# A change to a kernel

A Trainium2 kernel in raw Bass. Each change is traced through the code before it is run; then its result is given, and at the end why.

## The inputs

From the reference program:

~~~python
kernel_name = 'mk_macaron_d1_jaxref_r8_4761d8'
_drawn_inputs = setup_inputs
def setup_inputs(seed: int=0):
    np.random.seed(seed)
    _w = jnp.asarray
    def _L0_attn_setup():
        import jax, jax.numpy as jnp
        import numpy as np
        B, S, D = (2, 256, 256)
        H = 16
        HD = D // H
        key = jax.random.key(seed)
        ks = jax.random.split(key, 6)
        s = 1.0 / np.sqrt(D)
        return {'inputs': jax.random.normal(ks[0], (B, S, D), dtype=jnp.float32), 'w_q': jax.random.normal(ks[1], (D, D), dtype=jnp.float32) * s, 'w_k': jax.random.normal(ks[2], (D, D), dtype=jnp.float32) * s, 'w_v': jax.random.normal(ks[3], (D, D), dtype=jnp.float32) * s, 'w_o': jax.random.normal(ks[4], (D, D), dtype=jnp.float32) * s, 'b_o': jax.random.normal(ks[5], (D,), dtype=jnp.float32) * 0.02}
    _L0_attn_in = _L0_attn_setup()
    def _L0_ffn_setup():
        import jax, jax.numpy as jnp
        import numpy as np
        NUM_EXPERTS = 8
        TOP_K = 2
        key = jax.random.key(seed)
        ks = jax.random.split(key, 5)
        B, L, D, H = (2, 256, 256, 512)
        return {'layer_input': jax.random.normal(ks[0], (B, L, D), jnp.float32), 'router_weight': jax.random.normal(ks[1], (NUM_EXPERTS, D), jnp.float32) * 0.02, 'w_in': jax.random.normal(ks[2], (NUM_EXPERTS, 2 * H, D), jnp.float32) * 0.02, 'w_out': jax.random.normal(ks[3], (NUM_EXPERTS, D, H), jnp.float32) * 0.02, 'bias': jax.random.normal(ks[4], (D,), jnp.float32) * 0.02}
    _L0_ffn_in = _L0_ffn_setup()
    _d = {'L0_attn_inputs': _L0_attn_in['inputs'], 'L0_attn_w_q': _L0_attn_in['w_q'], 'L0_attn_w_k': _L0_attn_in['w_k'], 'L0_attn_w_v': _L0_attn_in['w_v'], 'L0_attn_w_o': _L0_attn_in['w_o'], 'L0_attn_b_o': _L0_attn_in['b_o'], 'L0_ffn_router_weight': _L0_ffn_in['router_weight'], 'L0_ffn_w_in': _L0_ffn_in['w_in'], 'L0_ffn_w_out': _L0_ffn_in['w_out'], 'L0_ffn_bias': _L0_ffn_in['bias']}
    _x0 = _d['L0_attn_inputs']
    _d['L0_attn_inputs'] = jax.random.normal(jax.random.fold_in(jax.random.key(seed), 1), (4, 256, 256), dtype=_x0.dtype)
    del _x0
    return _d
def setup_inputs(seed=0):
    import zlib
    import numpy as np
    out = dict(_drawn_inputs(seed))
    spreads = {}
    factors = {'L0_attn_b_o': 2.732,
     'L0_ffn_router_weight': 3.912,
     'L0_ffn_w_in': 3.387,
     'L0_ffn_w_out': 3.394}
    for name, (base, spread) in spreads.items():
        noise = np.random.default_rng([zlib.crc32(name.encode()), seed]).standard_normal(out[name].shape)
        drawn = base * np.exp(spread * noise) if base else spread * noise
        out[name] = jnp.asarray(drawn.astype(out[name].dtype))
    for name, factor in factors.items():
        out[name] = (out[name] * factor).astype(out[name].dtype)
    return out
~~~

## The kernel

This version passes the check below. Parts that the changes do not touch are left out, as marked.

~~~python
from contextlib import ExitStack
import numpy as np
import concourse.bass as bass
from concourse import mybir
ALU = mybir.AluOpType
ACT = mybir.ActivationFunctionType
F32 = mybir.dt.float32
F16 = mybir.dt.float16
BF16 = mybir.dt.bfloat16
I32 = mybir.dt.int32
U32 = mybir.dt.uint32
F32R = mybir.dt.float32r
AX_X = mybir.AxisListType.X
P = 128
BATCH, SEQ, D = 4, 256, 256
T = BATCH * SEQ
TILES = T // P
DK = D // P
E, TOPK, H = 8, 2, 512
HK = H // P
HEADS, HD = 16, 16
HPC = P // HD
HPAIRS = HEADS // 2
CPAIRS = HPC // 2
SLAG = 2
BLOCKS = (TOPK * T + E * (P - 1)) // P
EVEN, ODD = (BLOCKS + 1) // 2, BLOCKS // 2
PAIRS = TOPK * TILES
NEG = -1.0e30
AHEAD = 4
PEELED = 3
LOOPED = (BLOCKS - 2 - PEELED) // 2
AFTER = PEELED + 2 * LOOPED
STAGES = 3
CONSTS = 19
KSLOTS = 2
P_SCALE = 2.0 ** 15
VBANK = (3, 4, 5, 6, 5, 6, 5, 6)
VALUES = {1: (0, 4), 2: (4, 6), 3: (6, 8)}
LBANK = 3
CHUNK_STEP = (0, 3)
SUM_STEP, OUT_STEP = 5, 6
TPAIRS = TILES // 2
EPS = 1e-5
def build(nc, x_in, wq_in, wk_in, wv_in, wo_in, bo_in, wr_in, win_in, wout_in, bias_in, out):
    with ExitStack() as ctx:
        def sb(name, shape, dt=F32):
            return ctx.enter_context(nc.sbuf_tensor(name, shape, dt))
        def sem(name):
            return ctx.enter_context(nc.semaphore(name))
        bank = [ctx.enter_context(nc.psum_tensor(f"bank{i}", [P, 512], F32)) for i in range(8)]
        xn_dram = nc.dram_tensor("xn_scratch", (T, D), F32, kind="Internal").ap()
        y_dram = nc.dram_tensor("y_scratch", (TOPK * T + BLOCKS * P, D), F32, kind="Internal").ap()
        w_hi = sb("w_hi", [P, E, DK, 2 * H], F32R)
        w_lo = sb("w_lo", [P, E, DK, 2 * H], F32R)
        with ExitStack() as room:
            def room_sb(name, shape, dt=F32):
                return room.enter_context(nc.sbuf_tensor(name, shape, dt))
            wq, wk, wv, wo = [room_sb(name, [P, DK, D]) for name in ("wq", "wk", "wv", "wo")]
            v = room_sb("v", [P, TILES, HEADS, 3 * HD], BF16)
            v_rest = [room_sb(f"v_rest{u}", [P, HEADS, HD]) for u in range(2)]
            with ExitStack() as inner_room:
                k_head = [inner_room.enter_context(nc.sbuf_tensor(f"k_head{u}", [P, 2, 2, SEQ], F32R)) for u in range(KSLOTS)]
            xnT_late = room_sb("xnT_late", [P, DK, T])
        w_out = sb("w_out", [P, E, HK, D])
        ctxT = wv
        xT_hi = [sb(f"xT_hi{u}", [P, DK, P], F32R) for u in range(2)]
        xT_lo = [sb(f"xT_lo{u}", [P, DK, P], F32R) for u in range(2)]
        q_hi, q_lo = xT_hi, xT_lo
        with ExitStack() as room:
            pT_hi = [room_sb(f"pT_hi{u}", [P, 3, P], F16) for u in range(4)]
            pT_lo = [room_sb(f"pT_lo{u}", [P, 3, P], F16) for u in range(4)]
            ctxv = room_sb("ctxv", [P, 2, HEADS, HD])
            room_sb("xnT_place", [P, DK, T])
            probs = [room_sb(f"probs{u}", [P, 2, 3, P]) for u in range(2)]
            k_hi = room_sb("k_hi", [P, DK, SEQ], F32R)
            k_lo = room_sb("k_lo", [P, DK, SEQ], F32R)
        with ExitStack() as room:
            room_sb("block_place", [P, 2 * 2 * D + 2 * H])
            gT_hi = room_sb("gT_hi", [P, HK, P], F32R)
            gT_lo = room_sb("gT_lo", [P, HK, P], F32R)
            wo_hi = [room_sb(f"wo_hi{u}", [P, HK, D], F32R) for u in range(2)]
            wo_lo = room_sb("wo_lo", [P, HK, D], F32R)
        arena = sb("arena", [P, 2560 + TOPK * TILES * D])
        def view(base, at, shape, dt=F32, names="abc"):
            words = int(np.prod(shape)) // (1 if dt in (F32, F32R) else 2)
            v = base[:, at:at + words]
            if dt != F32:
                v = v.bitcast(dt)
# ... lines 90 to 117 left out
        before = sb("before", [P, P], F16)
# ... lines 119 to 136 left out
        gap = sb("gap", [P, TILES])
        e1 = sb("e1", [P, TILES])
# ... lines 139 to 193 left out
        gathered = [sem(f"gathered{u}") for u in range(2)]
# ... lines 195 to 211 left out
        v_rest_ready = sem("v_rest_ready")
        v_second_ready = sem("v_second_ready")
        v_ready = sem("v_ready")
# ... lines 215 to 229 left out
        ctx_copied = sem("ctx_copied")
        ctx_summed = sem("ctx_summed")
        ctx_ready = sem("ctx_ready")
        ctxT_done = sem("ctxT_done")
# ... lines 234 to 238 left out
        def after_first(f, j, n):
            return f or not isinstance(j, int) or j >= n
        def reach(eng, signal, count):
            if not isinstance(count, int) or count > 0:
                eng.wait_ge(signal, count)
        def sweep(eng, step):
            step(0, False, True)
            with eng.Fori(1, BATCH) as b:
                step(b, True, True)
            step(BATCH, True, False)
        def bc(ap, axis, shape):
            return ap.unsqueeze(axis).to_broadcast(shape)
# ... lines 251 to 255 left out
        def _(sp):
            for i in range(TPAIRS):
                rows = slice(2 * i, 2 * i + 2)
                sp.dma_start(x[:, rows, :], x_rows[:, rows, :]).then_inc(x_loaded[i], 16)
            sp.dma_start(wr[:, :, :], wr_in.rearrange("(k p) e -> p k e", p=P)).then_inc(small_loaded, 16)
            sp.dma_start(bias_half[:, :], bias_in.partition_broadcast(P)).then_inc(small_loaded, 16)
            sp.dma_start(bo[:, :], bo_in.partition_broadcast(P)).then_inc(small_loaded, 16)
            def load_w_out(e):
                sp.dma_start(w_out[:, e, :, :], wout_in[e].rearrange("(k p) n -> p k n", p=P)).then_inc(wout_loaded[e], 16)
            def pass_on_w_out(f):
                for e in range(E):
                    sp.wait_ge(wout_loaded[e], 16 * (f + 1))
                    sp.sem_inc(wout_ready)
            def split(e):
                sp.wait_ge(w_hi_ready, e + 1)
                sp.wait_ge(w_lo_front, e + 1)
                sp.wait_ge(w_lo_back, e + 1)
            for e in range(E):
                if e >= STAGES:
                    split(e - STAGES)
                sp.dma_start(stage[e % STAGES][:, :, :], win_in[e].rearrange("(k p) n -> p k n", p=P))\
                    .then_inc(stage_loaded[e % STAGES], 16)
                if e == STAGES - 1:
                    for room in range(free_experts):
                        load_w_out(room)
            for e in range(E - STAGES, E):
                split(e)
                for room in range(stage_room[e % STAGES], stage_room[e % STAGES] + 2):
                    load_w_out(room)
            pass_on_w_out(0)
            for f in range(2):
                if f == 0:
                    sp.wait_ge(y_done, BLOCKS)
                    for dst, src in ((wq, wq_in), (wk, wk_in), (wv, wv_in), (wo, wo_in)):
                        sp.dma_start(dst[:, :, :], src.rearrange("(k p) n -> p k n", p=P)).then_inc(attn_w_loaded, 16)
                else:
                    sp.wait_ge(logits_done, 2)
                    for e in range(E):
                        load_w_out(e)
                    pass_on_w_out(1)
                sp.wait_ge(scattered[0], 16 * EVEN * (f + 1))
                sp.wait_ge(scattered[1], 16 * ODD * (f + 1))
                for i in range(TPAIRS):
                    for k in range(TOPK):
                        sp.dma_start(y_in[:, 2 * i:2 * i + 2, k, :], y_rows[:, k, 2 * i:2 * i + 2, :])\
                            .then_inc(y_loaded[i], 16)
            for i in range(0, TILES, 2):
                sp.wait_ge(x_added, TILES + i + 2)
                sp.dma_start(out_rows[:, i:i + 2, :], x[:, i:i + 2, :]).then_inc(out_stored, 16)
            sp.wait_ge(out_stored, 16 * TPAIRS)
        @block.gpsimd
        def _(pool):
            steps = [0]
            def then(ins):
                steps[0] += 1
                ins.then_inc(const_step, 1)
                pool.wait_ge(const_step, steps[0])
            def iota(t, pattern, base, mult):
                then(pool.iota(t, pattern, base=base, channel_multiplier=mult, allow_small_or_imprecise_dtypes=True))
            def select(t, pattern, base, mult, op, fill):
                then(pool.affine_select(out=t, in_=t, pattern=pattern, compare_op=op, fill=fill, base=base,
                                        channel_multiplier=mult))
            then(pool.memset(ident[:, :], 0.0))
# ... lines 319 to 333 left out
            then(pool.memset(head_mask[:, :], 1.0))
            select(head_mask[:, :], [[-HD, HPC]], 0, 1, ALU.is_ge, 0.0)
            select(head_mask[:, :], [[HD, HPC]], HD - 1, -1, ALU.is_ge, 0.0)
            assert steps[0] == CONSTS
            pool.wait_ge(small_loaded, 48)
            then(pool.tensor_scalar(bias_half[:, :], bias_half[:, :], 0.5, None, ALU.mult))
            def inverse_root(phase, first=0, pairs=1):
                pool.wait_ge(var_ready, TPAIRS * phase + first + pairs)
                some = slice(2 * first, 2 * (first + pairs))
                pool.tensor_tensor(rstd[:, some], var_eps[:, some], minus_half[:, some], ALU.pow).then_inc(rstd_ready, pairs)
            def split_back(e):
                pool.wait_ge(w_hi_ready, e + 1)
                pool.tensor_tensor(w_lo[:, e, 1, :], stage[e % STAGES][:, 1, :], w_hi[:, e, 1, :].bitcast(F32),
                                   ALU.subtract).then_inc(w_lo_back, 1)
            def add_bias(phase, b):
                pool.wait_ge(xn_ready, TILES * (phase + 1))
                pool.tensor_tensor(x[:, :, :], x[:, :, :], bc(b[:, :], 1, [P, TILES, D]), ALU.add)\
                    .then_inc(bias_added, 1)
            def gather(f, j):
                if f or j >= 2:
                    pool.wait_ge(xT_in_psum, f * BLOCKS + max(j - 1, 0))
                pool.indirect_dma_start(out=xb[j % 2][:, :], out_offset=None, in_=xn_dram,
                                        in_offset=bass.IndirectOffsetOnAxis(ap=gather_row[:, j:j + 1], axis=0))\
                    .then_inc(gathered[j % 2], 16)
            def scatter(f, j):
                pool.wait_ge(y_copied, f * BLOCKS + j + 1)
                pool.indirect_dma_start(out=y_dram, in_=y[j % 2][:, :], in_offset=None,
                                        out_offset=bass.IndirectOffsetOnAxis(ap=scatter_row[:, j:j + 1], axis=0))\
                    .then_inc(scattered[j % 2], 16)
            def add_rows(i):
                for t in (2 * i, 2 * i + 1):
                    pool.wait_ge(y_scaled, t + 1)
                    pool.tensor_tensor(y_in[:, t, 1, :], y_in[:, t, 1, :], x[:, t, :], ALU.add).then_inc(y_added, 1)
            def ffn(f):
                if f == 0:
                    for i in range(TPAIRS):
                        inverse_root(0, i)
                    for e in range(STAGES + 2):
                        split_back(e)
                pool.wait_ge(plan_ready, f + 1)
                pool.wait_ge(xn_stored, 16 * (f + 1))
                if f:
                    for i in range(TPAIRS):
                        pool.wait_ge(y_loaded[i], 16 * TOPK)
                for j in range(AHEAD):
                    if f == 0 and j == 2:
                        for e in range(STAGES + 2, E):
                            split_back(e)
                    gather(f, j)
                pool.wait_ge(scatter_ready, f + 1)
                for j in range(BLOCKS):
                    if j + AHEAD < BLOCKS:
                        gather(f, j + AHEAD)
                    scatter(f, j)
                    if j == 2:
                        add_bias(2 * f, bias_half)
# ... lines 390 to 397 left out
            def mask_keys(b, s):
                g = b * HPAIRS + (s - SLAG)
                p = (s - SLAG) % HPAIRS
                c = p // CPAIRS
                pool.wait_ge(qk_ready, (b * HPAIRS + (s - SLAG - p)) // HPAIRS * DK + c + 1 if isinstance(b, int)
                             else b * DK + (c + 1 - (DK if s < SLAG else 0)))
                reach(pool, head_scored, g + (1 - KSLOTS))
                for hh in range(2):
                    h = 2 * p + hh
                    for part, k in enumerate((k_hi, k_lo)):
                        ins = pool.tensor_tensor(k_head[s % KSLOTS][:, part, hh, :], k[:, c, :].bitcast(F32),
                                                 head_mask[:, h % HPC:h % HPC + 1].to_broadcast([P, SEQ]), ALU.mult)
                ins.then_inc(k_head_ready, 1)
            def step(b, old, new):
                for s in range(HPAIRS):
                    if old if s < SLAG else new:
                        mask_keys(b, s)
                    if s in VALUES and not old:
                        for t in range(*VALUES[s]):
                            pool.wait_ge(v_second_ready, t + 1)
                            pool.tensor_tensor(v[:, t, :, 2 * HD:3 * HD], v_rest[t % 2][:, :, :], v[:, t, :, HD:2 * HD],
                                               ALU.subtract).then_inc(v_ready, 1)
            sweep(pool, step)
            inverse_root(2, 0, TPAIRS - 1)
            inverse_root(2, TPAIRS - 1)
            ffn(1)
        @block.scalar
        def _(act):
            def turn_out(phase, pairs=range(TPAIRS)):
                to = xnT_late if phase == 2 else xnT
                for pair in pairs:
                    act.wait_ge(xnT_in_psum, 4 * phase + pair + 1)
                    if phase == 1:
                        act.wait_ge(x_added, 4)
                    act.activation(to[:, :, pair * 256:(pair + 1) * 256],
                                   bank[pair % 2][:, :].rearrange("p (k t) -> p k t", k=DK), ACT.Copy)\
                        .then_inc(xnT_ready, 1)
            def scale_rows(i):
                act.wait_ge(y_loaded[i], 16 * TOPK)
                for t in (2 * i, 2 * i + 1):
                    act.activation(y_in[:, t, 1, :], y_in[:, t, 1, :], ACT.Copy, scale=gate[:, 1, t:t + 1])\
                        .then_inc(y_scaled, 1)
            def split_front(e):
                act.wait_ge(stage_loaded[e % STAGES], 16 * (e // STAGES + 1))
                act.activation(w_hi[:, e, :, :], stage[e % STAGES][:, :, :], ACT.Copy).then_inc(w_hi_ready, 1)
            def copy_xT(f, j, u):
                act.wait_ge(xT_in_psum, f * BLOCKS + j + 1)
                if after_first(f, j, 2):
                    act.wait_ge(b_done, f * BLOCKS + j - 1)
                act.activation(xT_hi[u][:, :, :], bank[5][:, 0:D].rearrange("p (k t) -> p k t", k=DK), ACT.Copy)\
                    .then_inc(xT_hi_ready, 1)
            def silu(f, j, u):
                act.wait_ge(a_done, f * BLOCKS + j + 1)
                if after_first(f, j, 1):
                    act.wait_ge(g_done, f * BLOCKS + j)
                act.activation(sa[:, :], bank[u][:, :], ACT.Silu).then_inc(silu_done, 1)
            def copy_gT(f, j):
                act.wait_ge(gT_in_psum, f * BLOCKS + j + 1)
                if after_first(f, j, 1):
                    act.wait_ge(y_done, f * BLOCKS + j)
                act.activation(gT_hi[:, :, :], bank[4][:, :].rearrange("p (c t) -> p c t", c=HK), ACT.Copy)\
                    .then_inc(gT_hi_ready, 1)
            def split_out(f, j, u):
                e = act.value_load(block_expert[0:1, bass.ds(j, 1)], min_val=0, max_val=E - 1)
                act.wait_ge(wout_ready, E * 2 if f else e + 1)
                if after_first(f, j, 2):
                    act.wait_ge(y_done, f * BLOCKS + j - 1)
                act.activation(wo_hi[u][:, :, :], w_out[:, bass.ds(e, 1), :, :].rearrange("p o c d -> p (o c) d"), ACT.Copy)\
                    .then_inc(wo_hi_ready, 1)
            def copy_y(f, j, u, scatters_before):
                act.wait_ge(y_done, f * BLOCKS + j + 1)
                if not isinstance(scatters_before, int) or scatters_before:
                    act.wait_ge(scattered[u], scatters_before * 16)
                act.activation(y[u][:, :], bank[6][:, 0:D], ACT.Copy).then_inc(y_copied, 1)
            def ffn(f):
                if f == 0:
                    split_front(0)
                turn_out(2 * f, range(TPAIRS) if f == 0 else (TPAIRS - 1,))
                act.wait_ge(xn_ready, TILES * (2 * f + 1))
                act.dma_start(xn_rows, (xn_late if f else xn)[:, :, :]).then_inc(xn_stored, 16)
                if f == 0:
                    for e in range(1, E - 2):
                        split_front(e)
                act.wait_ge(gap_ready, f + 1)
                act.activation(e1[:, :], gap[:, :], ACT.Exp).then_inc(e1_ready, 1)
                if f == 0:
                    for e in range(E - 2, E):
                        split_front(e)
                base = (EVEN * f, ODD * f)
                copy_xT(f, 0, 0)
                silu(f, 0, 0)
                copy_xT(f, 1, 1)
                act.wait_ge(plan_ready, f + 1)
                split_out(f, 0, 0)
                def body(j, u, of_parity, silu_next=True, copy_next=True):
                    if silu_next:
                        silu(f, j + 1, 1 - u)
                    copy_gT(f, j)
                    if silu_next:
                        split_out(f, j + 1, 1 - u)
                    if copy_next:
                        copy_xT(f, j + 2, u)
                    copy_y(f, j, u, of_parity + base[u])
                for j in range(PEELED):
                    body(j, j % 2, j // 2)
                with act.Fori(0, LOOPED) as i:
                    for u in range(2):
                        body(i * 2 + (PEELED + u), (PEELED + u) % 2, i + (PEELED + u) // 2)
                for j in range(AFTER, BLOCKS):
                    body(j, j % 2, j // 2, j + 1 < BLOCKS, j + 2 < BLOCKS)
            ffn(0)
            for i in range(TPAIRS):
                scale_rows(i)
            turn_out(1)
            act.wait_ge(x_added, TILES)
            def chunk(b, c):
                act.wait_ge(qk_done, b * DK + (c + 1))
                reach(act, head_scored, b * HPAIRS + (CPAIRS * (c + 1) - HPAIRS))
                act.activation(q_hi[c][:, :, :], bank[7][:, 0:SEQ].rearrange("p (q t) -> p q t", q=2), ACT.Copy, scale=1.0 / SEQ ** 0.5)
                act.activation(k_hi[:, c, :], bank[7][:, SEQ:2 * SEQ], ACT.Copy).then_inc(qk_hi_ready, 1)
            def exps(b, s):
                g = b * HPAIRS + (s - SLAG)
                p, u = (s - SLAG) % HPAIRS, s % 2
                batch = b if s >= SLAG else b - 1
                act.wait_ge(tail_max_done, g + 1)
                reach(act, probsT_done, g * 2 - 2)
                for hh in range(2):
                    h = 2 * p + hh
                    act.activation(probs[u][:, hh, 1:3, :],
                                   bank[u][:, hh * SEQ:(hh + 1) * SEQ].rearrange("p (k t) -> p k t", k=2), ACT.Exp,
                                   bias=neg_max[u][:, 1, hh:hh + 1],
                                   accum_out=row_sum[:, bass.ds(batch, 1), 1, h:h + 1]).then_inc(tail_probs_ready, 1)
                act.wait_ge(head_max_done, g + 1)
                for hh in range(2):
                    h = 2 * p + hh
                    act.activation(probs[u][:, hh, 0, :], bank[2][:, P * hh:P * (hh + 1)], ACT.Exp,
                                   bias=neg_max[u][:, 0, hh:hh + 1],
                                   accum_out=row_sum[:, bass.ds(batch, 1), 0, h:h + 1]).then_inc(head_probs_ready, 1)
            def high(b, s):
                g = b * HPAIRS + (s - SLAG - 1)
                for hh in range(2):
                    act.wait_ge(probsT_done, g * 2 + (hh + 1))
                    reach(act, pv_done, g * 2 + (hh - 3))
                    act.activation(pT_hi[(s - 1) % 2 * 2 + hh][:, :, :],
                                   bank[3 + hh][:, 0:3 * P].rearrange("p (k t) -> p k t", k=3),
                                   ACT.Copy, scale=P_SCALE).then_inc(pT_hi_ready, 1)
            def step(b, old, new):
                for s in range(HPAIRS):
                    if new and s in CHUNK_STEP:
                        chunk(b, CHUNK_STEP.index(s))
                    if old and s == OUT_STEP:
                        act.wait_ge(ctxT_done, b)
                        act.activation(ctxT[:, :, :], bank[7][:, :].rearrange("p (k t) -> p k t", k=DK), ACT.Copy)\
                            .then_inc(ctxT_ready, 1)
                        if not new:
                            turn_out(2, range(TPAIRS - 1))
                    if old if s < SLAG else new:
                        exps(b, s)
                    if s in VALUES and not old:
                        first, last = VALUES[s]
                        for t in range(first, last + 1):
                            if t < last:
                                act.wait_ge(v_done, t + 1)
                                act.activation(v[:, t, :, 0:HD],
                                               bank[VBANK[t]][:, 0:D].rearrange("p (h d) -> p h d", h=HEADS),
                                               ACT.Copy).then_inc(v_first_ready, 1)
                            if t > first:
                                act.wait_ge(v_rest_ready, t)
                                act.activation(v[:, t - 1, :, HD:2 * HD], v_rest[(t - 1) % 2][:, :, :], ACT.Copy)\
                                    .then_inc(v_second_ready, 1)
                    if old and s == SUM_STEP - 1:
                        act.wait_ge(pv_done, b * HEADS)
                        for qt in range(2):
                            cv = bank[5 + qt][:, :].rearrange("p (h w) -> p h w", w=2 * HD)
                            act.activation(ctxv[:, qt, :, :], cv[:, :, HD:2 * HD], ACT.Copy, scale=1.0 / P_SCALE)\
                                .then_inc(ctx_copied, 1)
                    if old if s < SLAG + 1 else new:
                        high(b, s)
            sweep(act, step)
            ffn(1)
        @block.vector
        def _(dve):
            steps = [0]
            def then(ins):
                steps[0] += 1
                ins.then_inc(route_step, 1)
                dve.wait_ge(route_step, steps[0])
# ... lines 585 to 599 left out
            def normalise(phase, before=None):
                for i in range(TPAIRS + 1):
# ... lines 602 to 605 left out
                    if i >= 1:
                        scale(phase, i - 1)
            def split_low(e):
                dve.wait_ge(w_hi_ready, e + 1)
                dve.tensor_tensor(w_lo[:, e, 0, :], stage[e % STAGES][:, 0, :], w_hi[:, e, 0, :].bitcast(F32),
                                  ALU.subtract).then_inc(w_lo_front, 1)
            def route(f):
                te = [P, TILES, E]
                if f == 0:
                    split_low(0)
                    split_low(1)
                dve.wait_ge(logits_done, f + 1)
                logits = bank[LBANK][:, 0:TILES * E].rearrange("p (i e) -> p i e", e=E)
# ... lines 619 to 628 left out
                dve.tensor_tensor(chosen[:, :, :], choice[:, 0, :, :], choice[:, 1, :, :], ALU.add).then_inc(chosen_ready, 1)
                dve.tensor_tensor(gap[:, :], best[:, :, 1], best[:, :, 0], ALU.subtract).then_inc(gap_ready, 1)
                if f == 0:
                    split_low(2)
                dve.wait_ge(ranks_done, f + 1)
                then(dve.tensor_tensor(over_edge[:, :, :], bc(bank[6][:, 0:E], 2, [P, E, E]),
# ... lines 635 to 651 left out
                                  ALU.is_equal).then_inc(hot_ready, 1)
                then(dve.tensor_tensor(past[:, :, :], bc(end_block[:, :], 1, [P, BLOCKS, E]),
                                       bc(block_no[:, :], 2, [P, BLOCKS, E]), ALU.is_le))
                then(dve.tensor_reduce(block_expert_f[:, :], past[:, :, :], AX_X, ALU.add))
                then(dve.tensor_scalar(block_expert[:, :], block_expert_f[:, :], float(E - 1), None, ALU.min))
                if f == 0:
                    split_low(3)
                dve.wait_ge(pairs_done, f + 1)
                pair_of = bank[7][:, 0:BLOCKS]
                then(dve.tensor_scalar(pair_i[:, :], pair_of, 1.0, 1.0, ALU.max, ALU.subtract))
                dve.tensor_scalar(gather_row[:, :], pair_i[:, :], T - 1, None, ALU.bitwise_and).then_inc(plan_ready, 1)
                then(dve.scalar_tensor_tensor(empty[:, :], pair_of, 0.0, trash_id[:, :], ALU.is_equal, ALU.mult))
                dve.scalar_tensor_tensor(scatter_row[:, :], pair_of, 1.0, empty[:, :], ALU.subtract, ALU.add)\
                    .then_inc(scatter_ready, 1)
                if f == 0:
                    for e in range(4, E):
                        split_low(e)
                dve.wait_ge(e1_ready, f + 1)
                then(dve.tensor_scalar(den[:, :], e1[:, :], 1.0, None, ALU.add))
                then(dve.reciprocal(den[:, :], den[:, :]))
                then(dve.tensor_scalar(gate[:, 0, :], den[:, :], 0.5, None, ALU.mult))
                then(dve.tensor_tensor(gate[:, 1, :], gate[:, 0, :], e1[:, :], ALU.mult))
            def copy_xT_low(f, j, u):
                dve.wait_ge(xT_hi_ready, f * BLOCKS + j + 1)
                if after_first(f, j, 2):
                    dve.wait_ge(b_done, f * BLOCKS + j - 1)
                dve.tensor_tensor(xT_lo[u][:, :, :], bank[5][:, 0:D].rearrange("p (k t) -> p k t", k=DK),
                                  xT_hi[u][:, :, :].bitcast(F32), ALU.subtract).then_inc(xT_lo_ready, 1)
            def expert(j):
                return dve.value_load(block_expert[0:1, bass.ds(j, 1)], min_val=0, max_val=E - 1)
            def split_out_low(f, j, u, e):
# ... lines 683 to 687 left out
            def copy_gT_low(f, j):
                dve.wait_ge(gT_hi_ready, f * BLOCKS + j + 1)
                dve.tensor_tensor(gT_lo[:, :, :], bank[4][:, :].rearrange("p (c t) -> p c t", c=HK),
                                  gT_hi[:, :, :].bitcast(F32), ALU.subtract).then_inc(gT_lo_ready, 1)
            def gated(f, j, u):
                dve.wait_ge(b_done, f * BLOCKS + j + 1)
                dve.wait_ge(silu_done, f * BLOCKS + j + 1)
                if after_first(f, j, 1):
                    dve.wait_ge(gT_in_psum, f * BLOCKS + j)
                dve.tensor_tensor(g[:, :], sa[:, :], bank[2 + u][:, :], ALU.mult).then_inc(g_done, 1)
            def add_rows(f, i):
                dve.wait_ge(y_loaded[i], 16 * TOPK * (f + 1))
                tiles = (2 * i, 2 * i + 1)
                if f:
                    for t in tiles:
                        ins = dve.scalar_tensor_tensor(y_in[:, t, 1, :], y_in[:, t, 1, :], gate[:, 1, t:t + 1], x[:, t, :],
                                                       ALU.mult, ALU.add)
                    then(ins)
                for t in tiles:
                    if not f:
                        dve.wait_ge(y_added, t + 1)
                    dve.scalar_tensor_tensor(x[:, t, :], y_in[:, t, 0, :], gate[:, 0, t:t + 1], y_in[:, t, 1, :],
                                             ALU.mult, ALU.add).then_inc(x_added, 1)
                dve.wait_ge(x_added, TILES * f + 2 * i + 2)
            def ffn(f):
                route(f)
                copy_xT_low(f, 0, 0)
                copy_xT_low(f, 1, 1)
                first = expert(0)
                gated(f, 0, 0)
                split_out_low(f, 0, 0, first)
                def body(j, u, gate_next=True, copy_next=True):
                    if gate_next:
                        e = expert(j + 1)
                    copy_gT_low(f, j)
                    if copy_next:
                        copy_xT_low(f, j + 2, u)
                    if gate_next:
                        gated(f, j + 1, 1 - u)
                        split_out_low(f, j + 1, 1 - u, e)
                for j in range(PEELED):
                    body(j, j % 2)
                with dve.Fori(0, LOOPED) as i:
                    for u in range(2):
                        body(i * 2 + (PEELED + u), (PEELED + u) % 2)
                for j in range(AFTER, BLOCKS):
                    body(j, j % 2, j + 1 < BLOCKS, j + 2 < BLOCKS)
                dve.wait_ge(bias_added, 2 * f + 1)
# ... lines 736 to 739 left out
            def chunk(b, c):
                dve.wait_ge(qk_hi_ready, b * DK + (c + 1))
                dve.scalar_tensor_tensor(q_lo[c][:, :, :], bank[7][:, 0:SEQ].rearrange("p (q t) -> p q t", q=2),
                                         1.0 / SEQ ** 0.5, q_hi[c][:, :, :].bitcast(F32),
                                         ALU.mult, ALU.subtract)
                dve.tensor_tensor(k_lo[:, c, :], bank[7][:, SEQ:2 * SEQ], k_hi[:, c, :].bitcast(F32), ALU.subtract)\
                    .then_inc(qk_ready, 1)
            def maxima(b, s, tail):
                g = b * HPAIRS + (s - SLAG)
                u = s % 2
                if tail:
                    dve.wait_ge(tail_scored, g + 1)
                    reach(dve, tail_probs_ready, g * 2 - 2)
                    dve.tensor_reduce(neg_max[u][:, 1, :], bank[u][:, :].rearrange("p (h k) -> p h k", h=2),
                                      AX_X, ALU.max, negate=True).then_inc(tail_max_done, 1)
# ... lines 755 to 765 left out
            def add_up(b):
                sums = row_sum[:, bass.ds(b - 1, 1), :, :].rearrange("p o q h -> p (o q) h")
                dve.wait_ge(pv_done, b * HEADS)
                dve.reciprocal(inv_sum[:, :, :], sums).then_inc(inv_ready, 1)
                for qt in range(2):
                    cv = bank[5 + qt][:, :].rearrange("p (h w) -> p h w", w=2 * HD)
                    dve.wait_ge(ctx_copied, b * 2 + (qt - 1))
                    dve.scalar_tensor_tensor(ctxv[:, qt, :, :], cv[:, :, 0:HD], 1.0 / P_SCALE, ctxv[:, qt, :, :],
                                             ALU.mult, ALU.add).then_inc(ctx_summed, 1)
            def divide(b):
                dve.wait_ge(inv_ready, b)
                dve.wait_ge(ctx_summed, b * 2)
                for qt in range(2):
                    ins = dve.tensor_tensor(ctxv[:, qt, :, :], ctxv[:, qt, :, :],
                                            bc(inv_sum[:, qt, :], 2, [P, HEADS, HD]), ALU.mult)
                ins.then_inc(ctx_ready, 1)
            def add_attention(b):
                dve.wait_ge(o_done, b)
                rows = x[:, bass.ds(b * 2 - 2, 2), :]
                dve.tensor_tensor(rows, rows, bank[7][:, :].rearrange("p (q d) -> p q d", q=2), ALU.add)\
                    .then_inc(attn_added, 1)
# ... lines 787 to 799 left out
            def step(b, old, new):
                for s in range(HPAIRS):
                    if old and s == SUM_STEP:
                        add_up(b)
                    if old and s == OUT_STEP + 1:
                        add_attention(b)
                    if old if s < SLAG else new:
                        maxima(b, s, True)
                    if new and s in CHUNK_STEP:
                        chunk(b, CHUNK_STEP.index(s))
                    if old if s < SLAG else new:
                        maxima(b, s, False)
                    if s == SUM_STEP - 1 and not new:
                        sum_up(0, TPAIRS - 1)
                    if old and s == SUM_STEP:
                        divide(b)
                        if not new:
                            for i in range(TPAIRS - 1):
                                scale(2, i)
                    if old if s < SLAG + 2 else new:
                        low(b, s)
                    if s in VALUES and not old:
                        for t in range(*VALUES[s]):
                            dve.wait_ge(v_first_ready, t + 1)
                            reach(dve, v_ready, t - 1)
                            dve.tensor_tensor(v_rest[t % 2][:, :, :],
                                              bank[VBANK[t]][:, 0:D].rearrange("p (h d) -> p h d", h=HEADS),
                                              v[:, t, :, 0:HD], ALU.subtract).then_inc(v_rest_ready, 1)
                    if old and s == OUT_STEP + 1:
                        measure_batch(b)
            sweep(dve, step)
            sum_up(TPAIRS - 1, 1)
            scale(2, TPAIRS - 1)
            ffn(1)
            for i in range(TPAIRS):
                add_rows(1, i)
        @block.tensor
        def _(pe):
            def turn(phase, pairs=range(TPAIRS)):
                source = xn_late if phase == 2 else xn
                for pair in pairs:
# ... lines 841 to 849 left out
            def score_experts(f, pairs):
                source = xnT_late if f else xnT
                for pair in pairs:
                    pe.wait_ge(xnT_ready, 8 * f + pair + 1)
                    for i in (2 * pair, 2 * pair + 1):
                        for k in range(DK):
                            last = pe.matmul(bank[LBANK][:, i * E:(i + 1) * E], source[:, k, i * P:(i + 1) * P], wr[:, k, :],
                                             start=(k == 0), stop=(k == DK - 1))
                    if pair == TPAIRS - 1:
                        last.then_inc(logits_done, 1)
            def route(f):
                pe.wait_ge(chosen_ready, f + 1)
                flat = chosen[:, :, :].rearrange("p i e -> p (i e)")
                pe.matmul(bank[4][:, 0:TILES * E], before[:, :], flat, start=True, stop=False, skip_group_check=True)
                for i in range(TILES - 1):
                    left = TILES - 1 - i
                    pe.matmul(bank[4][:, (i + 1) * E:TILES * E].rearrange("p (i e) -> p i e", e=E), ones[:, :],
                              bc(chosen[:, i, :], 1, [P, left, E]), start=False, stop=(left == 1), skip_group_check=True)
                for i in range(TILES):
                    last = pe.matmul(bank[6][:, 0:E], ones[:, :], chosen[:, i, :], start=(i == 0), stop=(i == TILES - 1))
                last.then_inc(ranks_done, 1)
                pe.wait_ge(hot_ready, f + 1)
                for q in range(PAIRS):
                    last = pe.matmul(bank[7][:, 0:BLOCKS], row_hot[:, q, :], blk_pair[:, q, :], start=(q == 0),
                                     stop=(q == PAIRS - 1))
                last.then_inc(pairs_done, 1)
            def turn_block(f, j, u, gathers):
                pe.wait_ge(gathered[u], gathers * 16)
                if after_first(f, j, 1):
                    pe.wait_ge(xT_lo_ready, f * BLOCKS + j)
# ... lines 880 to 882 left out
            def expert(j):
                return pe.value_load(block_expert[0:1, bass.ds(j, 1)], min_val=0, max_val=E - 1)
# ... lines 885 to 920 left out
            def ffn(f):
                if f == 0:
                    for pair in range(TPAIRS):
                        turn(0, (pair,))
                        if pair == 0:
                            pe.wait_ge(small_loaded, 48)
                        else:
                            score_experts(0, (pair - 1,))
                else:
                    turn(2, (TPAIRS - 1,))
                score_experts(f, (TPAIRS - 1,))
                route(f)
                pe.wait_ge(plan_ready, f + 1)
                base = (EVEN * f, ODD * f)
                turn_block(f, 0, 0, base[0] + 1)
                first = expert(0)
                project(f, 0, 0, 0, first)
                project(f, 0, 0, 1, first)
                second = expert(1)
                turn_block(f, 1, 1, base[1] + 1)
                project(f, 1, 1, 0, second)
                turn_gated(f, 0, 0)
                project(f, 1, 1, 1, second)
                def body(j, u, of_parity, gated_next=True, block_next=True):
                    if block_next:
                        e = expert(j + 2)
                        turn_block(f, j + 2, u, of_parity + (base[u] + 2))
                    combine(f, j, u)
                    if block_next:
                        project(f, j + 2, u, 0, e)
                    if gated_next:
                        turn_gated(f, j + 1, 1 - u)
                    if block_next:
                        project(f, j + 2, u, 1, e)
                for j in range(PEELED):
                    body(j, j % 2, j // 2)
                with pe.Fori(0, LOOPED) as i:
                    for u in range(2):
                        body(i * 2 + (PEELED + u), (PEELED + u) % 2, i + (PEELED + u) // 2)
                for j in range(AFTER, BLOCKS):
                    body(j, j % 2, j // 2, j + 1 < BLOCKS, j + 2 < BLOCKS)
# ... lines 962 to 966 left out
            def chunk(b, c):
                reach(pe, qk_ready, b * DK + c)
                for w, to in ((wq, 0), (wk, SEQ)):
                    for k in range(DK):
                        last = pe.matmul(bank[7][:, to:to + SEQ], w[:, k, c * P:(c + 1) * P], xnT[:, k, bass.ds(b * SEQ, SEQ)],
                                         start=(k == 0), stop=(k == DK - 1))
                last.then_inc(qk_done, 1)
            def values(first, last):
                for t in range(first, last):
                    reach(pe, v_rest_ready, t - 1 if t >= 4 else 0)
                    for k in range(DK):
                        last = pe.matmul(bank[VBANK[t]][:, 0:D], xnT[:, k, t * P:(t + 1) * P], wv[:, k, :],
                                         start=(k == 0), stop=(k == DK - 1))
                    last.then_inc(v_done, 1)
            def scores(b, s, tail):
                g = b * HPAIRS + (s - SLAG)
                c, u = (s - SLAG) % HPAIRS // CPAIRS, s % 2
                keys = k_head[s % KSLOTS]
                mask = bc(neg_mask[:, :], 1, [P, 2, P])
                if tail:
                    pe.wait_ge(k_head_ready, g + 1)
                    reach(pe, tail_probs_ready, g * 2 - 2)
                    to = bank[u][:, :].rearrange("p (h k) -> p h k", h=2)
                else:
                    reach(pe, head_probs_ready, g * 2)
                    to = bank[2][:, 0:2 * P].rearrange("p (h k) -> p h k", h=2)
                width = SEQ if tail else P
                for n, (q, part) in enumerate(((q_hi[c], 0), (q_hi[c], 1), (q_lo[c], 0))):
                    pe.matmul(to, q[:, 1 if tail else 0, :], keys[:, part, :, 0:width], start=(n == 0), stop=False)
                pe.matmul(to[:, :, width - P:width], ident_b[:, :], mask, start=False, stop=True)\
                    .then_inc(tail_scored if tail else head_scored, 1)
            def turn_probs(b, s):
                g = b * HPAIRS + (s - SLAG - 2)
                for hh in range(2):
                    pe.wait_ge(head_probs_ready, g * 2 + (hh + 1))
                    reach(pe, pT_lo_ready, g * 2 + (hh - 1))
                    for i in range(3):
                        last = pe.transpose(bank[3 + hh][:, i * P:(i + 1) * P], probs[s % 2][:, hh, i, :], ident[:, :])
                    last.then_inc(probsT_done, 1)
            def weigh(b, s):
                g = b * HPAIRS + (s - SLAG - 3)
                ago = s < SLAG + 3
                for hh in range(2):
                    h = 2 * ((s - SLAG - 3) % HPAIRS) + hh
                    u = (s - 1) % 2 * 2 + hh
                    pe.wait_ge(pT_lo_ready, g * 2 + (hh + 1))
                    both, second = slice(2 * HD * h, 2 * HD * (h + 1)), slice(2 * HD * h + HD, 2 * HD * (h + 1))
                    for i, (qt, kt) in enumerate(((0, 0), (1, 0), (1, 1))):
                        rows = v[:, bass.ds(b * 2 + (kt - 2 * ago), 1), h, :]
                        to = bank[5 + qt]
                        pe.matmul(to[:, both], pT_hi[u][:, i, :], rows[:, :, 0:2 * HD], start=(kt == 0), stop=False)
                        pe.matmul(to[:, second], pT_hi[u][:, i, :], rows[:, :, 2 * HD:3 * HD], start=False, stop=False)
                        last = pe.matmul(to[:, both], pT_lo[u][:, i, :], rows[:, :, 0:2 * HD], start=False, stop=(kt == qt))
                    last.then_inc(pv_done, 1)
            def turn_context(b, new):
# ... lines 1022 to 1029 left out
            def project_out(b):
                pe.wait_ge(ctxT_ready, b)
                for qt in range(2):
                    for c in range(DK):
                        last = pe.matmul(bank[7][:, qt * D:(qt + 1) * D], ctxT[:, c, qt * P:(qt + 1) * P], wo[:, c, :],
                                         start=(c == 0), stop=(c == DK - 1))
                last.then_inc(o_done, 1)
            def step(b, old, new):
                for s in range(HPAIRS):
                    if old and s == OUT_STEP:
                        turn_context(b, new)
                    if old if s < SLAG else new:
                        scores(b, s, True)
                    if old if s < SLAG + 2 else new:
                        if not old and s == SLAG + 2:
                            pe.wait_ge(v_rest_ready, TILES)
                        turn_probs(b, s)
                    if new and s in CHUNK_STEP:
                        chunk(b, CHUNK_STEP.index(s))
                    if old if s < SLAG else new:
                        scores(b, s, False)
                    if old if s < SLAG + 3 else new:
                        if s == SLAG + 3:
                            pe.wait_ge(*((ctx_summed, b * 2) if old else (v_ready, TILES)))
                        weigh(b, s)
                    if s in VALUES and not old:
                        values(*VALUES[s])
                    if old and s == OUT_STEP:
                        if not new:
                            turn(2, range(TPAIRS - 1))
                        project_out(b)
                        if not new:
                            score_experts(1, range(TPAIRS - 1))
                if old and new:
                    pe.wait_ge(attn_added, b)
            sweep(pe, step)
            ffn(1)
def kernel(**inputs):
    import concourse.bacc as bacc
    from concourse.bass_utils import run_bass_kernel_spmd
    def lay(name, turned=False):
        a = np.asarray(inputs[name])
        return np.ascontiguousarray(np.swapaxes(a, -1, -2) if turned else a)
    arrays = {
        "x": lay("L0_attn_inputs"),
        "wq_t": lay("L0_attn_w_q", True),
        "wk_t": lay("L0_attn_w_k", True),
        "wv_t": lay("L0_attn_w_v", True),
        "wo_t": lay("L0_attn_w_o", True),
# ... lines 1079 to 1085 left out
    ins = [nc.dram_tensor(f"in_{n}", a.shape, F32, kind="ExternalInput").ap() for n, a in arrays.items()]
    out = nc.dram_tensor("out", (BATCH, SEQ, D), F32, kind="ExternalOutput").ap()
# ... lines 1088 to 1090 left out
~~~

## The check

Each version is built for the chip and then run in the instruction-level simulator with its race detector on. The run must end, and the outputs must be finite and agree with the reference within bounds. A version can fail by a data race, a semaphore race, a deadlock, NaN or inf, wrong values, a read of memory that it has not written, or a refusal by the build. The simulator fills memory that was never written with NaN and refuses most reads of bytes that still belong to an earlier tile.

## Change 1, to the kernel above

~~~diff
--- before.py
+++ after.py
@@ -36,7 +36,9 @@
 KSLOTS = 2
 P_SCALE = 2.0 ** 15
 VBANK = (3, 4, 5, 6, 5, 6, 5, 6)
-VALUES = {1: (0, 4), 2: (4, 6), 3: (6, 8)}
+VALUES = {1: (0, 4), 3: (4, 6), 4: (6, 8)}
+THIRDS = {3: (0, 4), 4: (4, 6), 5: (6, 8)}
+VSLOTS = 4
 LBANK = 3
 CHUNK_STEP = (0, 3)
 SUM_STEP, OUT_STEP = 5, 6
@@ -58,7 +60,7 @@
                 return room.enter_context(nc.sbuf_tensor(name, shape, dt))
             wq, wk, wv, wo = [room_sb(name, [P, DK, D]) for name in ("wq", "wk", "wv", "wo")]
             v = room_sb("v", [P, TILES, HEADS, 3 * HD], BF16)
-            v_rest = [room_sb(f"v_rest{u}", [P, HEADS, HD]) for u in range(2)]
+            v_rest = [room_sb(f"v_rest{u}", [P, HEADS, HD]) for u in range(VSLOTS)]
             with ExitStack() as inner_room:
                 k_head = [inner_room.enter_context(nc.sbuf_tensor(f"k_head{u}", [P, 2, 2, SEQ], F32R)) for u in range(KSLOTS)]
             xnT_late = room_sb("xnT_late", [P, DK, T])
@@ -291,6 +293,9 @@
                 else:
                     sp.wait_ge(logits_done, 2)
                     for e in range(E):
+                        if e == E // 2:
+                            sp.wait_ge(gathered[0], 16 * (EVEN + 1))
+                            sp.wait_ge(gathered[1], 16 * (ODD + 1))
                         load_w_out(e)
                     pass_on_w_out(1)
                 sp.wait_ge(scattered[0], 16 * EVEN * (f + 1))
@@ -412,10 +417,10 @@
                 for s in range(HPAIRS):
                     if old if s < SLAG else new:
                         mask_keys(b, s)
-                    if s in VALUES and not old:
-                        for t in range(*VALUES[s]):
+                    if s in THIRDS and not old:
+                        for t in range(*THIRDS[s]):
                             pool.wait_ge(v_second_ready, t + 1)
-                            pool.tensor_tensor(v[:, t, :, 2 * HD:3 * HD], v_rest[t % 2][:, :, :], v[:, t, :, HD:2 * HD],
+                            pool.tensor_tensor(v[:, t, :, 2 * HD:3 * HD], v_rest[t % VSLOTS][:, :, :], v[:, t, :, HD:2 * HD],
                                                ALU.subtract).then_inc(v_ready, 1)
             sweep(pool, step)
             inverse_root(2, 0, TPAIRS - 1)
@@ -480,11 +485,11 @@
                         split_front(e)
                 act.wait_ge(gap_ready, f + 1)
                 act.activation(e1[:, :], gap[:, :], ACT.Exp).then_inc(e1_ready, 1)
+                base = (EVEN * f, ODD * f)
+                copy_xT(f, 0, 0)
                 if f == 0:
                     for e in range(E - 2, E):
                         split_front(e)
-                base = (EVEN * f, ODD * f)
-                copy_xT(f, 0, 0)
                 silu(f, 0, 0)
                 copy_xT(f, 1, 1)
                 act.wait_ge(plan_ready, f + 1)
@@ -506,6 +511,7 @@
                 for j in range(AFTER, BLOCKS):
                     body(j, j % 2, j // 2, j + 1 < BLOCKS, j + 2 < BLOCKS)
             ffn(0)
+            act.activation(e1[:, :], gap[:, :], ACT.Exp)
             for i in range(TPAIRS):
                 scale_rows(i)
             turn_out(1)
@@ -563,7 +569,7 @@
                                                ACT.Copy).then_inc(v_first_ready, 1)
                             if t > first:
                                 act.wait_ge(v_rest_ready, t)
-                                act.activation(v[:, t - 1, :, HD:2 * HD], v_rest[(t - 1) % 2][:, :, :], ACT.Copy)\
+                                act.activation(v[:, t - 1, :, HD:2 * HD], v_rest[(t - 1) % VSLOTS][:, :, :], ACT.Copy)\
                                     .then_inc(v_second_ready, 1)
                     if old and s == SUM_STEP - 1:
                         act.wait_ge(pv_done, b * HEADS)
@@ -664,7 +670,7 @@
                 dve.scalar_tensor_tensor(scatter_row[:, :], pair_of, 1.0, empty[:, :], ALU.subtract, ALU.add)\
                     .then_inc(scatter_ready, 1)
                 if f == 0:
-                    for e in range(4, E):
+                    for e in range(4, E - 2):
                         split_low(e)
                 dve.wait_ge(e1_ready, f + 1)
                 then(dve.tensor_scalar(den[:, :], e1[:, :], 1.0, None, ALU.add))
@@ -712,6 +718,9 @@
             def ffn(f):
                 route(f)
                 copy_xT_low(f, 0, 0)
+                if f == 0:
+                    for e in range(E - 2, E):
+                        split_low(e)
                 copy_xT_low(f, 1, 1)
                 first = expert(0)
                 gated(f, 0, 0)
@@ -821,8 +830,8 @@
                     if s in VALUES and not old:
                         for t in range(*VALUES[s]):
                             dve.wait_ge(v_first_ready, t + 1)
-                            reach(dve, v_ready, t - 1)
-                            dve.tensor_tensor(v_rest[t % 2][:, :, :],
+                            reach(dve, v_ready, t + 1 - VSLOTS)
+                            dve.tensor_tensor(v_rest[t % VSLOTS][:, :, :],
                                               bank[VBANK[t]][:, 0:D].rearrange("p (h d) -> p h d", h=HEADS),
                                               v[:, t, :, 0:HD], ALU.subtract).then_inc(v_rest_ready, 1)
                     if old and s == OUT_STEP + 1:
@@ -1050,7 +1059,7 @@
                         scores(b, s, False)
                     if old if s < SLAG + 3 else new:
                         if s == SLAG + 3:
-                            pe.wait_ge(*((ctx_summed, b * 2) if old else (v_ready, TILES)))
+                            pe.wait_ge(*((ctx_summed, b * 2) if old else (v_ready, 2)))
                         weigh(b, s)
                     if s in VALUES and not old:
                         values(*VALUES[s])
@@ -1060,6 +1069,8 @@
                         project_out(b)
                         if not new:
                             score_experts(1, range(TPAIRS - 1))
+                if not old:
+                    pe.wait_ge(v_ready, TILES)
                 if old and new:
                     pe.wait_ge(attn_added, b)
             sweep(pe, step)
~~~

### Trace

1. Hunks in order.
- Constants: `VALUES` steps move to 1, 3, 4; new `THIRDS` (steps 3, 4, 5); `VSLOTS = 4`.
- `v_rest` grows from 2 to 4 buffers of [128, 16, 16] fp32.
- SP: waits on `gathered[0]`, `gathered[1]` before `load_w_out(4)` at f = 1.
- Pool: third part of `v` keyed by `THIRDS`, slot `t % 4`.
- ACT ffn: `copy_xT(f, 0, 0)` moves ahead of `split_front(6)`, `split_front(7)`.
- ACT: an extra Exp writes `e1` from `gap` after `ffn(0)`, no wait, no increment.
- ACT: second part of `v` reads slot `(t - 1) % 4`.
- DVE: `split_low(6)`, `(7)` move from `route` to after `copy_xT_low(0, 0, 0)`.
- DVE: `v_rest` slot `t % 4`, wait `v_ready >= t - 3`.
- PE: first `weigh` waits `v_ready >= 2`; new `v_ready >= 8` after step 0.

2. Space. `v_rest` adds 2 × 1024 = 2 KiB per partition. The first room now holds 8192 (weights) + 12288 (`v`) + 4096 + 8192 (`k_head` under `xnT_late`) = 32768 bytes. `w_out` is 8 × 4 × 256 × 4 = 32768 bytes and is allocated after the room closes, so the room fits exactly under it and the peak stays. Other allocations are left out; no total can be formed. `xnT_late` now spans experts 6 and 7 of `w_out`; all reloads follow `sp.wait_ge(logits_done, 2)`, after its last PE read.

3. SP waits. EVEN = 12, ODD = 11 (BLOCKS = (2048 + 1016) // 128 = 23). Targets are 208 and 192, the first gather of each parity in ffn(1). Can Pool reach them without `wout_ready`? It needs `plan_ready >= 2`, `xn_stored >= 32`, `y_loaded[i] >= 32` for every i, and `xT_in_psum >= 23` for j = 0, 1; none depends on the reload of `w_out`. Can a later gather overtake the count? Gather j = 2 waits `xT_in_psum >= 24`, which follows `pe.wait_ge(gathered[0], 208)` in `turn_block`; j = 3 likewise follows 192. Both values are met by one DMA only.

4. ffn(0) reorder: a cycle? ACT `copy_xT(0,0,0)` needs `xT_in_psum >= 1`, so PE `turn_block` needs gather 0. Pool first runs `split_back(0..4)`, needing `w_hi_ready >= 5`; ACT has issued `split_front(0..5)` by then. `split_front(5)` needs stage load 5, which needs `split(2)`: `w_lo_front >= 3` from `split_low(2)` in `route`, before `ranks_done`. `plan_ready` comes in `route`, gathers 0 and 1 precede `split_back(5..7)`. DVE does `split_low(4)`, `(5)`, waits `e1_ready`, which ACT raises before `copy_xT`. Then `split_front(6)` needs `split(3)` and `split_front(7)` needs `split(4)`, both met by DVE and Pool already. DVE `split_low(6)`, `(7)` follow, then `copy_xT_low(0,1,1)`. The chain runs through. The waits of `project` on `w_hi`/`w_lo` are left out.

5. The extra Exp on `e1`. Last readers: DVE `den = e1 + 1` and `gate[:, 1] = gate[:, 0] * e1`, each closed by `then` on `route_step`. DVE later raises `xT_lo_ready`, PE waits on it in `turn_block`, ACT waits `xT_in_psum` and `y_done` up to 23; the reads are complete before the write. Previous write of `e1` was waited on by DVE (`e1_ready`), same chain. Next writer of `gap`: DVE `route(1)`, and next writer of `e1`: ACT in ffn(1). ACT's neighbours `scale_rows` raise `y_scaled`; the Trainium skill, PSUM — Partial Sum Buffer, gives the ScalarE queue as strict FIFO, and later ACT increments (`qk_hi_ready`, `pT_hi_ready`) are waited on long before `route(1)`. The value rewritten equals the old one.

6. `v_rest` slots. DVE t = 4 writes slot 0 after `v_ready >= 1` (Pool read t = 0, which followed `v_second_ready >= 1`, ACT's read). t = 7 needs `v_ready >= 4`. t = 0..3 wait on nothing, fresh slots. Overwrites are ordered.

7. Deadlock in step 0? PE s=1 `values(0,4)` into banks 3, 4, 5, 6. ACT s=1 and DVE s=1 interleave through `v_first_ready`/`v_rest_ready` with no Pool need. Pool: mask g=0 (s=2), mask g=1 (s=3, `head_scored >= 0`), thirds 0..3, mask g=2 (`head_scored >= 1`), thirds 4, 5, mask g=3, thirds 6, 7. DVE s=3 t=4, 5 needs `v_ready` 1, 2 from Pool s=3: available. PE s=4 begins `scores(g=2, tail)` needing Pool's mask g=2: available after thirds 0..3.

8. PE at s=4 then runs, for the first batch:
`if not old and s == SLAG + 2: pe.wait_ge(v_rest_ready, TILES)` before `turn_probs`. This line is unchanged; `SLAG + 2` = 4, TILES = 8. In the passing code all values were issued at s ≤ 3. Now `VALUES[4] = (6, 8)`, and `values(*VALUES[s])` stands later in the same iteration s=4, after this wait. Who raises `v_rest_ready` to 8? Only DVE's subtract, once per t. Count 7 needs t = 6: `dve.wait_ge(v_first_ready, 7)`, which needs ACT's copy after `act.wait_ge(v_done, 7)`, which needs PE's matmuls for t = 6 in `values(6, 8)`. PE has issued only t = 0..5 (s=1 and s=3), so `v_done` = 6 and `v_rest_ready` stops at 6. PE waits for 8 and never issues t = 6. Step 0 is called as `step(0, False, True)`: old is False, s=4 is not below `SLAG + 2`, so the condition takes `new` = True and the wait is emitted. The diff context around the PE step shows no edit of that line. The cycle PE → DVE → ACT → PE holds on every schedule.

9. Anything failing earlier in step 0? PE `values(4,6)` at s=3 writes bank 5 after `v_rest_ready >= 3` (t = 2 read done) and bank 6 after `>= 4` (t = 3). Banks 0, 1, 2, 7 are used by scores and chunks as before. ACT's and DVE's reads of one value bank are ordered by `v_first_ready`. No conflict precedes the stall.

10. Remaining places, never reached: first `weigh` with `v_ready >= 2` reads tiles 0, 1 only, but writes banks 5, 6, whose readers for t = 6, 7 would be ordered only by the wait of step 8. The end wait `v_ready >= 8` covers later batches.

11. Weighing. The ffn(0) changes and the extra Exp close on printed chains, with `project` unseen; a race report there is possible but unlikely. The wait `v_rest_ready >= 8` ahead of `values(6, 8)` on the same engine is certain. The forecast is a deadlock in the first attention batch.

Verdict before the run: it deadlocks (chance of passing: 3 in 100).

### Result

The version deadlocked.

~~~text
DeadlockException: Deadlock detected!
simulate(): machine quiescent with 12 timeline(s) still parked — deadlock:
  Core 0: PE waits for DVE, DVE waits for PE.
  The program has branches, so an instruction said to be still to come may never run.
  Core 0: PE is stuck at I-3840 (EventSemaphore, just before kernel.py:1013): v_rest_ready (Sem167) is 6 and must be >= 8. DVE I-2391 (TensorTensor, kernel.py:834) would add 1, but comes 4 instructions after I-2384, where DVE is stuck; 1 more instruction would add to it.
  Core 0: DVE is stuck at I-2384 (TensorReduce, kernel.py:766): head_scored (Sem175) is 2 and must be >= 3. PE I-3852 (Matmult, kernel.py:1005) would add 1, but comes 10 instructions after I-3840, where PE is stuck; 13 more instructions would add to it.
  Core 0: SP is stuck at I-131 (DMACopy, kernel.py:266): logits_done (Sem137) is 1 and must be >=
~~~

## Trying a fix

Step 8 found it: PE I-3840 wants `v_rest_ready` 8 but has 6, and DVE I-2384 wants `head_scored` 3 behind that stall. The message is cut at SP. The full count guards banks 5 and 6, so it belongs before the first `weigh`, after `values(6, 8)`.

~~~diff
--- before.py
+++ after.py
@@ -1051,6 +1051,4 @@
                         scores(b, s, True)
                     if old if s < SLAG + 2 else new:
-                        if not old and s == SLAG + 2:
-                            pe.wait_ge(v_rest_ready, TILES)
                         turn_probs(b, s)
                     if new and s in CHUNK_STEP:
@@ -1060,4 +1058,6 @@
                     if old if s < SLAG + 3 else new:
                         if s == SLAG + 3:
+                            if not old:
+                                pe.wait_ge(v_rest_ready, TILES)
                             pe.wait_ge(*((ctx_summed, b * 2) if old else (v_ready, 2)))
                         weigh(b, s)
~~~

`turn_probs` writes banks 3 and 4, whose readers PE already awaited through `v_rest_ready >= 4` in `values(4, 6)`. The moved wait covers banks 5 and 6. DVE's last subtract needs `v_ready >= 4` from Pool's step 3 and ACT's first copies at step 4, neither needing `weigh`. Space and totals stay unchanged. The risk is a fault behind left-out lines, such as `project` or the arena views after the ffn(0) reorder; a pass is likely. Chance of passing: 87 in 100.

The patched version passed the check.

The run confirms that moving the full `v_rest_ready` wait past `values(6, 8)` clears the deadlock; no chip ran the patched version. It cures the fault and keeps the whole change. PE still awaits all eight tiles before the first `weigh`, which banks 5 and 6 require. Banks 3 and 4 are now covered by the `v_rest_ready >= 4` wait inside `values(4, 6)`, and also through the `tail_probs_ready >= 2` wait in `scores` at s = 4; a further schedule move must keep their last reads, of t = 0 and t = 1, ordered before the first `turn_probs`; a `v_rest_ready` count of 2 is enough for that. No run tested the other hunks alone.

## Why change 1 failed

The rule comes from the code: a wait cannot be met by increments that depend on instructions after it in the same engine's stream. Before the change PE had issued all eight value tiles by s = 3, so at s = 4 the full count depended on nothing behind the wait.

A chip would hang too (not run): the Trainium skill, Debugging Trainium Hangs, lists unsatisfiable semaphore waits as a cause.

The trace in hindsight. Step 8 decided it. Its loop through ACT's `v_done` wait is a real dependency, but not where DVE parks; DVE stops earlier, on `head_scored` in the left-out part of `maxima`.

Step 10's exposure of banks 5 and 6 is closed in the patched version by the wait for 8 before `weigh`.

Step 4 rested on the left-out waits of `project`, and steps 3 and 5 partly on the left-out end of `turn_block`. The patched version keeps those edits and the larger `v_rest`, which settles steps 2 to 6 for the check only.

To carry over. When a schedule table such as `VALUES` moves work to a later step, list every wait on a count that work raises, unchanged lines included, and check that nothing the count depends on now stands behind the wait on the waiting engine. If the wait is lowered or moved, make sure that the last reads of each bank it used to guard are still ordered before the bank's next write.
